# A change to a kernel

A Trainium2 kernel in Tile for eight cores. Each change is traced through the code before it is run; then its result is given, and at the end why.

## The inputs

From the reference program:

~~~python
kernel_name = 'mk_audio_tower_d1_tok_audfeat768_r4_4eade9'
~~~

The reference program's inputs, by name, type and shape, before any split over the cores:

~~~text
x: bfloat16 [128, 125, 192]
L0_tok_gamma: bfloat16 [192]
L0_tok_beta: bfloat16 [192]
L0_tok_w: bfloat16 [192]
L0_tok_b: bfloat16 [1]
L0_attn_w_qkv: bfloat16 [192, 2304]
L0_attn_w_out: bfloat16 [768, 192]
L0_attn_b_out: bfloat16 [192]
L0_ffn_shared_gate: bfloat16 [192, 384]
L0_ffn_shared_up: bfloat16 [192, 384]
L0_ffn_shared_down: bfloat16 [384, 192]
L0_ffn_routed_gate: bfloat16 [3, 192, 384]
L0_ffn_routed_up: bfloat16 [3, 192, 384]
L0_ffn_routed_down: bfloat16 [3, 384, 192]
L0_ffn_router_w: bfloat16 [192, 3]
L0_ffn_routing_bias: bfloat16 [3]
~~~

## The kernel

This version passes the check below. Parts that the changes do not touch are left out, as marked.

~~~python
import numpy as np
import ml_dtypes
from contextlib import ExitStack
import concourse.bass as bass
import concourse.tile as tile
from concourse import mybir
BF = mybir.dt.bfloat16
F32 = mybir.dt.float32
I32 = mybir.dt.int32
ACT = mybir.ActivationFunctionType
ALU = mybir.AluOpType
AX = mybir.AxisListType
ET = mybir.EngineType
NB, NT, KP, D = 16, 125, 87, 192
H, DH, E, I = 12, 64, 3, 384
HP = H // 2
INNER = H * DH
BS = [4, 4, 4, 4]
NG = len(BS)
OB = [sum(BS[:g]) for g in range(NG)]
MB = max(BS)
PM = 116
def gt(g):
    return BS[g] * KP
def nch(g):
    return -(-gt(g) // PM)
def cn(g):
    return -(-gt(g) // nch(g))
def c0(g, c):
    return min(c * cn(g), gt(g) - cn(g))
EPS = 1e-5
BIG = 1e26
TAB = "exp_and_others"
TAB0 = "natural_log_exp_and_others"
def input_shard_spec():
    return {"x": (("core_a", "core_b", "hbm"), None, None)}
def kernel(tc, ins, outs):
# ... lines 38 to 46 left out
    with ExitStack() as es:
        cp = es.enter_context(tc.sbuf_pool(name="const", bufs=1))
        wk = es.enter_context(tc.sbuf_pool(name="work", bufs=2))
        pp = es.enter_context(tc.psum_pool(name="ps", bufs=8))
        es.enter_context(tc.manual_schedule(engines={ET.PE, ET.Activation, ET.DVE, ET.Pool}))
        TT = nc.vector.tensor_tensor
        STT = nc.vector.scalar_tensor_tensor
        TS = nc.vector.tensor_scalar
        MM = nc.tensor.matmul
        def ps(dtype=F32):
            return pp.tile([128, 512 if dtype == F32 else 1024], dtype, name="bank", tag="bank")
        dma = nc.sync.dma_start
        cb = cp.tile([128, 128 + KP], BF, name="cb")
        tri = cp.tile([128, NT], F32, name="tri")
        x_sb = cp.tile([128, NB, D], BF, name="x_sb")
        gb = cp.tile([128, 3, D], BF, name="gb")
        b0 = cp.tile([128, 1], BF, name="b0")
        xv = x[:, :, :].rearrange("b n d -> n b d")
        def load_x(g):
            dma(out=x_sb[:NT, OB[g]:OB[g] + BS[g], :], in_=xv[:, OB[g]:OB[g] + BS[g], :])
        hb = BS[0] // 2
        dma(out=x_sb[:NT, 0:hb, :], in_=xv[:, 0:hb, :])
        dma(out=x_sb[:NT, hb:BS[0], :], in_=xv[:, hb:BS[0], :])
        dma(out=gb[:, 0, :], in_=ins["L0_tok_gamma"][:].partition_broadcast(128))
        dma(out=gb[:, 1, :], in_=ins["L0_tok_w"][:].partition_broadcast(128))
        dma(out=cb[:, :], in_=cb_d[:, :])
        dma(out=tri[:, :], in_=tri_d[:, :])
        dma(out=gb[:, 2, :], in_=ins["L0_tok_beta"][:].partition_broadcast(128))
        dma(out=b0[:, :], in_=ins["L0_tok_b"][:].partition_broadcast(128))
        load_x(1)
        wqkv = cp.tile([128, 2, 3 * INNER], BF, name="wqkv")
        dma(out=wqkv[:, 0, :], in_=ins["L0_attn_w_qkv"][0:128, :])
        dma(out=wqkv[64:128, 1, :], in_=ins["L0_attn_w_qkv"][128:192, :])
# ... lines 80 to 83 left out
        dma(out=x_sb[NT:NT + 1, :, :], in_=ins["L0_attn_b_out"][:].partition_broadcast(NB).unsqueeze(0))
        wo = cp.tile([128, HP, D], BF, name="wo")
        dma(out=wo[:, :, :], in_=ins["L0_attn_w_out"][:, :].rearrange("(a p) d -> p a d", p=128))
        rw = cp.tile([128, 3, E], BF, name="rw")
        rwd = ins["L0_ffn_router_w"]
        dma(out=rw[:, 0, :], in_=rwd[0:128, :])
        dma(out=rw[0:64, 1, :], in_=rwd[128:192, :])
        dma(out=rw[64:128, 1, :], in_=rwd[0:64, :])
        dma(out=rw[:, 2, :], in_=rwd[64:192, :])
        rb = cp.tile([128, E], BF, name="rb")
        dma(out=rb[:, :], in_=ins["L0_ffn_routing_bias"][:].partition_broadcast(128))
        wgu = cp.tile([128, 2, 2, 4, I], BF, name="wgu")
# ... lines 96 to 102 left out
        wd = cp.tile([128, 4, 3, D], BF, name="wd")
        dma(out=wd[:, 0, :, :], in_=ins["L0_ffn_shared_down"][:, :].rearrange("(a p) d -> p a d", p=128))
        dma(out=wd[:, 1:4, :, :].rearrange("p e a d -> p (e a) d"),
            in_=ins["L0_ffn_routed_down"][:, :, :].rearrange("e (a p) d -> p (e a) d", p=128))
        ones = cp.tile([128, 1], BF, name="ones")
        P = cp.tile([128, NB, 2 * PM + KP], BF, name="P")
        V1 = [cp.tile([128, MB, H, DH + 1], BF, name=f"V{i}") for i in range(2)]
        zz = cp.tile([128, NB, H], F32, name="zz")
        am = cp.tile([128, 4], F32, name="am")
        fl = cp.tile([128, 1], F32, name="fl")
        epst = cp.tile([128, 1], F32, name="epst")
        nc.gpsimd.memset(epst[:, :], EPS)
        mhalf = cp.tile([128, MB], F32, name="mhalf")
        nmr = cp.tile([128, NB], F32, name="nmr")
        nc.gpsimd.memset(mhalf[:, :], -0.5)
        nc.gpsimd.memset(P[96:128, 0:BS[0], PM:PM + KP], 1.0)
        nc.vector.memset(wqkv[0:64, 1, :], 0.0)
        nc.vector.memset(V1[0][:, :, :, DH:], 1.0)
        warm = cp.tile([128, 512], BF, name="warm")
        nc.vector.memset(warm[:, :], 0.0)
        nc.gpsimd.memset(P[96:128, OB[1]:OB[2], PM:PM + KP], 1.0)
        nc.gpsimd.memset(V1[1][:, :, :, DH:], 1.0)
        nc.gpsimd.memset(ones[:, :], 1.0)
        nc.gpsimd.memset(fl[:, :], 0.0)
        nc.gpsimd.memset(P[:, 0:OB[1], PM + KP:], 0.0)
        nc.gpsimd.memset(P[96:128, OB[2]:, PM:PM + KP], 1.0)
        last = range(OB[NG - 1], NB)
        P3 = cp.tile([128, BS[-1], 7 * KP], BF, name="P3")
        def fills():
            nc.gpsimd.memset(P[:, :, 0:PM], 0.0)
            nc.gpsimd.memset(P[:, OB[1]:, PM + KP:], 0.0)
            nc.gpsimd.memset(P3[:, :, 0:3 * KP], 0.0)
            nc.gpsimd.memset(P3[:, :, 4 * KP:], 0.0)
            nc.gpsimd.memset(P3[96:128, :, 3 * KP:4 * KP], 1.0)
            nc.gpsimd.memset(wgu[64:128, 1, :, :, :].bitcast(F32), 0.0)
        nc.scalar.preload_act_table_set(TAB0)
        gw = cp.tile([128, D], F32, name="gw")
        junk = cp.tile([128, 2, D], F32, name="junk")
        bw = cp.tile([128, D], F32, name="bw")
        gj = cp.tile([128, D], F32, name="gj")
        gsum = cp.tile([128, 1], F32, name="gsum")
        bsum = cp.tile([128, 1], F32, name="bsum")
        csum = cp.tile([128, 1], F32, name="csum")
        xn = cp.tile([128, NB, D], BF, name="xn")
        rank = cp.tile([128, NB], F32, name="rank")
        sc = cp.tile([128, NB], F32, name="sc")
        rstd = cp.tile([128, NB], F32, name="rstd")
        mv = cp.tile([128, NB, 2], F32, name="mv")
        G = [dict() for _ in range(NG)]
        MC = max(nch(g) for g in range(NG))
        def rsqrt(o, var, tmp):
            nc.gpsimd.tensor_scalar(out=tmp, in0=var, scalar1=EPS, scalar2=None, op0=ALU.add)
            nc.gpsimd.tensor_tensor(out=o, in0=tmp, in1=mhalf[:o.shape[0], 0:o.shape[1]], op=ALU.pow)
        ticks = [0]
        due = {}
        def defer(d, f):
            due.setdefault(ticks[0] + d, []).append(f)
        def run(fs):
            for f in fs:
                ticks[0] += 1
                for q in due.pop(ticks[0], []):
                    q()
                f()
        def chain(fs, first=1, per=1):
            for i, f in enumerate(fs):
                defer(first + i // per, f)
        def flush():
            while due:
                ticks[0] += 1
                for q in due.pop(ticks[0], []):
                    q()
        def sel_a(g, per=1):
# ... lines 175 to 178 left out
            dot = wk.tile([128, MB], F32, name="dot")
            st = wk.tile([128, MB, 6], F32, name="st")
            t = wk.tile([128, 6, MB], F32, name="tsm")
            ib = wk.tile([128, MB], I32, name="ib")
            s3 = wk.tile([128, 3, MB], BF, name="s3")
# ... lines 184 to 186 left out
            def bn(i):
                nc.vector.bn_stats(out=st[:n, i, :], in_=x_sb[:n, bs[i], :])
            def ag(i):
                nc.vector.bn_aggr(out=mv[:n, bs[i], :], in_=st[:n, i, :])
            def dt(i):
                STT(out=junk[:n, i % 2], in0=x_sb[:n, bs[i], :], scalar=1.0, in1=gw[:n], op0=ALU.mult, op1=ALU.mult,
                    accum_out=dot[:n, i:i + 1])
            def acts():
                nc.scalar.activation(out=v, in_=var, func=ACT.Ln, bias=epst[:n, 0:1])
                nc.scalar.activation(out=y, in_=v, func=ACT.Exp, scale=-0.5)
            def sq():
                TT(out=y2, in0=y, in1=y, op=ALU.mult)
            def vy():
                STT(out=a, in0=var, scalar=EPS, in1=y2, op0=ALU.add, op1=ALU.mult)
            def wf():
                TS(out=a, in0=a, scalar1=-0.5, scalar2=1.5, op0=ALU.mult, op1=ALU.add)
            def yw():
                TT(out=y, in0=y, in1=a, op=ALU.mult)
            def shift():
                TS(out=ib[:n, 0:nb], in0=v.bitcast(I32), scalar1=1, scalar2=None, op0=ALU.arith_shift_right)
            def magic():
                TS(out=y.bitcast(I32), in0=ib[:n, 0:nb], scalar1=-1, scalar2=0x5f375a86, op0=ALU.mult, op1=ALU.add)
            def ve():
                TS(out=v, in0=var, scalar1=EPS, scalar2=None, op0=ALU.add)
            def cen():
                STT(out=u, in0=mean, scalar=gsum[:n, 0:1], in1=dot[:n, 0:nb], op0=ALU.mult, op1=ALU.add)
            def uy():
                TT(out=u, in0=u, in1=y, op=ALU.mult)
            def fin():
                TT(out=r, in0=u, in1=a, op=ALU.mult)
            def rs():
                TT(out=rstd[:n, gs], in0=y, in1=a, op=ALU.mult)
            def nm():
                STT(out=nmr[:n, gs], in0=mean, scalar=-1.0, in1=rstd[:n, gs], op0=ALU.mult, op1=ALU.mult)
            def sc1():
                TS(out=s3[:n, 0, 0:nb], in0=r, scalar1=csum[:n, 0:1], scalar2=None, op0=ALU.add)
                TS(out=sc[:n, gs], in0=r, scalar1=csum[:n, 0:1], scalar2=None, op0=ALU.add)
            def sc2():
                TT(out=s3[:n, 1, 0:nb], in0=sc[:n, gs], in1=s3[:n, 0, 0:nb], op=ALU.subtract)
                TT(out=v, in0=sc[:n, gs], in1=s3[:n, 0, 0:nb], op=ALU.subtract)
            def sc3():
                TT(out=s3[:n, 2, 0:nb], in0=v, in1=s3[:n, 1, 0:nb], op=ALU.subtract)
            def norm():
                for b in bs:
                    if g == 0:
                        nc.scalar.activation(out=xn[:n, b, :], in_=x_sb[:n, b, :], func=ACT.Identity,
                                             scale=rstd[:n, b:b + 1], bias=nmr[:n, b:b + 1])
                    else:
                        nc.gpsimd.tensor_scalar(out=xn[:n, b, :], in0=x_sb[:n, b, :], scalar1=rstd[:n, b:b + 1],
                                                scalar2=nmr[:n, b:b + 1], op0=ALU.mult, op1=ALU.add)
            def weights():
                nc.gpsimd.tensor_tensor(out=gw[:], in0=gb[:, 0, :], in1=gb[:, 1, :], op=ALU.mult)
                nc.gpsimd.tensor_tensor(out=bw[:], in0=gb[:, 2, :], in1=gb[:, 1, :], op=ALU.mult)
            def bias():
                nc.scalar.activation(out=gj[:], in_=gw[:], func=ACT.Copy, scale=-1.0, accum_out=gsum[:])
                nc.scalar.activation(out=gj[:], in_=bw[:], func=ACT.Copy, accum_out=bsum[:])
            def both(*f):
                return lambda: [q() for q in f]
            B = lambda i: (lambda: bn(i))
            A = lambda i: (lambda: ag(i))
            T = lambda i: (lambda: dt(i))
# ... lines 248 to 260 left out
            fs += [both(sq, cen), vy, both(wf, uy), both(rs, fin), nm, both(sc1, norm), sc2, sc3]
            chain(fs, per=per)
        def sel_b(g):
            bs = range(OB[g], OB[g] + BS[g])
            n = NT
            s3 = G[g]["s3"]
            if g == 0:
                sr = [ps() for _ in bs]
                row = lambda i: sr[i][:n, 0:n]
            else:
                sr = [ps() for _ in range(-(-BS[g] // 4))]
                row = lambda i: sr[i // 4][:n, (i % 4) * n:(i % 4 + 1) * n]
            for i, b in enumerate(bs):
                for k in range(3):
                    MM(row(i), lhsT=s3[:n, k, i:i + 1].to_broadcast([n, n]), rhs=ident[:n, :n], start=(k == 0), stop=(k == 2))
            jk = wk.tile([128, 2, NT], BF, name="jk")
            def rk(b, i):
                STT(out=jk[:n, i % 2], in0=row(i), scalar=sc[:n, b:b + 1], in1=tri[:n],
                    op0=ALU.subtract, op1=ALU.is_gt, accum_out=rank[:n, b:b + 1])
            def oh(b):
                TS(out=P[:n, b, PM:PM + KP], in0=iota[:n], scalar1=rank[:n, b:b + 1], scalar2=None, op0=ALU.is_equal)
                if g == NG - 1:
                    nc.gpsimd.tensor_copy(out=P3[:n, b - OB[g], 3 * KP:4 * KP], in_=P[:n, b, PM:PM + KP])
            for i, b in enumerate(bs):
                rk(b, i)
                if i > 0:
                    oh(b - 1)
            oh(bs[-1])
        def sel_c(g):
            n = NT
            T = gt(g)
            G[g]["xnT"] = xnT = wk.tile([128, 2, MB * KP], BF, name="xnT")
            for k in range(2):
                gx = ps()
                for i in range(BS[g]):
                    b = OB[g] + i
                    MM(gx[:, i * KP:(i + 1) * KP], lhsT=xn[:n, b, k * 64:k * 64 + 128], rhs=P[:n, b, PM:PM + KP],
                       start=True, stop=True)
                if k == 0 or g > 0:
                    nc.scalar.copy(out=xnT[:, k, 0:T], in_=gx[:, 0:T])
                else:
                    nc.vector.tensor_copy(out=xnT[:, k, 0:T], in_=gx[:, 0:T])
        def alloc_qkv(g):
            G[g]["qT"] = wk.tile([128, HP, MB * KP], BF, name="qT")
            G[g]["kT"] = wk.tile([128, HP, MB * KP], BF, name="kT")
            G[g]["oT"] = wk.tile([128, HP, MB * KP], BF, name="oT", bufs=3)
        def qk_unit(g, p):
            xnT = G[g]["xnT"]
            T = gt(g)
            for j in range(2):
                t = ps()
                e0 = j * INNER + p * 128
                for k in range(2):
                    MM(t[:, 0:T], lhsT=wqkv[:, k, e0:e0 + 128], rhs=xnT[:, k, 0:T], start=(k == 0), stop=(k == 1))
                if j == 0:
                    nc.scalar.copy(out=G[g]["qT"][:, p, 0:T], in_=t[:, 0:T])
                else:
                    (nc.scalar.copy if p % 2 else nc.vector.tensor_copy)(out=G[g]["kT"][:, p, 0:T], in_=t[:, 0:T])
        def v_unit(g, b):
            xnT = G[g]["xnT"]
            bs = slice(b * KP, (b + 1) * KP)
            for j in range(2):
                t = ps()
                e0 = 2 * INNER + j * 384
                for k in range(2):
                    MM(t[:KP, 0:384], lhsT=xnT[:, k, bs], rhs=wqkv[:, k, e0:e0 + 384], start=(k == 0), stop=(k == 1))
                nc.scalar.copy(out=V1[g % 2][:KP, b, j * 6:(j + 1) * 6, 0:DH],
                               in_=t[:KP, 0:384].rearrange("p (h d) -> p h d", h=6))
        def qkv_units(g):
            alloc_qkv(g)
            return [lambda p=p: qk_unit(g, p) for p in range(HP)] + [lambda b=b: v_unit(g, b) for b in range(BS[g])]
        def at_r(g, u, mx=False):
# ... lines 333 to 336 left out
            def scores(T, a, bb, start):
                for j in range(3):
                    for par in range(2):
                        r = slice(par * 64, par * 64 + 64)
                        MM(T[par][:KP, j * KP:(j + 1) * KP], lhsT=a[r, hf * 3 + j, bs], rhs=bb[r, hf * 3 + j, bs],
                           start=start, stop=True, skip_group_check=not start)
            if mx:
                S = [ps(), ps()]
                scores(S, qT, kT, True)
                nm = wk.tile([128, 2, 3], BF, name="nm", bufs=1)
# ... lines 347 to 349 left out
            T = [ps(), ps()]
# ... lines 351 to 356 left out
            at = wk.tile([128, 2, w], BF, name="at", bufs=4)
# ... lines 358 to 360 left out
        def at_c(g, u):
            at = G[g]["at", u]
            b, hf = divmod(u, 2)
            O = ps()
            for j in range(3):
                for par in range(2):
                    i = 2 * j + par
                    MM(O[:KP, i * (DH + 1):(i + 1) * (DH + 1)], lhsT=at[:KP, par, j * KP:(j + 1) * KP],
                       rhs=V1[g % 2][:KP, b, hf * 6 + i, :], start=True, stop=True)
            if hf == 0:
                G[g]["o", b] = wk.tile([128, H, DH], BF, name="o", bufs=3)
            Ov = O[:KP, 0:6 * (DH + 1)].rearrange("p (h d) -> p h d", h=6)
            hs = slice(hf * 6, hf * 6 + 6)
            z = zz[:KP, OB[g] + b, hs]
            nc.vector.reciprocal(out=z, in_=Ov[:, :, DH])
            ob = G[g]["o", b]
            defer(1, lambda: TT(out=ob[:KP, hs, :], in0=Ov[:, :, 0:DH], in1=z.unsqueeze(2).to_broadcast([KP, 6, DH]), op=ALU.mult))
        def at_x(g, b):
            o = G[g]["o", b]
            tp = ps(BF)
            for p in range(HP):
                nc.tensor.transpose(tp[:, p * 88:p * 88 + KP], in_=o[:KP, 2 * p:2 * p + 2, :].rearrange("p h d -> p (h d)"),
                                    identity=ident[:KP, :KP])
            nc.scalar.copy(out=G[g]["oT"][:, :, b * KP:(b + 1) * KP], in_=tp[:, 0:HP * 88].rearrange("p (a n) -> p a n", a=HP)[:, :, 0:KP])
        def alloc_ffn(g):
            G[g]["h"] = wk.tile([128, MC, D], F32, name="h", bufs=3)
            G[g]["hn"] = wk.tile([128, MC, 2 * D], BF, name="hn")
            G[g]["hnT"] = wk.tile([128, 3, MB * KP], BF, name="hnT")
            G[g]["lp"] = None
        def wout(g, c):
            n = cn(g)
            hp = ps()
            hs = hp[:n, 0:D]
            if g == NG - 1:
                bl = list(range(BS[g]))
                pl = lambda b: P3[:NT + 1, b, 3 * KP - b * KP + c:3 * KP - b * KP + c + nch(g) * (n - 1) + 1:nch(g)]
                ol = lambda p: G[g]["oT"][:, p, c:c + nch(g) * (n - 1) + 1:nch(g)]
            else:
                t0 = c0(g, c)
                bl = list(range(t0 // KP, (t0 + n - 1) // KP + 1))
                pl = lambda b: P[:NT + 1, OB[g] + b, PM + t0 - b * KP:PM + t0 - b * KP + n]
                ol = lambda p: G[g]["oT"][:, p, t0:t0 + n]
            for i, b in enumerate(bl):
                MM(hs, lhsT=pl(b), rhs=x_sb[:NT + 1, OB[g] + b, :], start=(i == 0), stop=False)
            for p in range(HP):
                MM(hs, lhsT=ol(p), rhs=wo[:, p, :], start=False, stop=(p == HP - 1))
            st = wk.tile([128, 6], F32, name="st2")
            nc.vector.bn_stats(out=st[:n, :], in_=hs)
            nc.scalar.copy(out=G[g]["h"][:n, c, :], in_=hs)
            m2 = wk.tile([128, 4], F32, name="m2", bufs=3)
            def stat():
                nc.vector.bn_aggr(out=m2[:n, 0:2], in_=st[:n, :])
                rsqrt(m2[:n, 2:3], m2[:n, 1:2], m2[:n, 3:4])
                if g == NG - 1:
                    nc.gpsimd.tensor_scalar(out=m2[:n, 3:4], in0=m2[:n, 0:1], scalar1=m2[:n, 2:3], scalar2=-1.0,
                                            op0=ALU.mult, op1=ALU.mult)
            G[g]["m2", c] = m2
            if g == NG - 1:
                chain([stat, lambda: ln_a(g, c), lambda: ln_b(g, c)])
            else:
                chain([stat, lambda: None, lambda: None, lambda: ln_a(g, c), lambda: ln_b(g, c)])
        def ln_a(g, c):
            n = cn(g)
            h, m2 = G[g]["h"], G[g]["m2", c]
            hf = wk.tile([128, D], F32, name="hf", bufs=3)
            outs2 = [hf[:n, :], G[g]["hn"][:n, c, 0:D]]
            if g == NG - 1:
                nc.scalar.activation(out=outs2.pop(0), in_=h[:n, c, :], func=ACT.Identity, scale=m2[:n, 2:3], bias=m2[:n, 3:4])
            for o in outs2:
                TS(out=o, in0=h[:n, c, :], scalar1=m2[:n, 0:1], scalar2=m2[:n, 2:3], op0=ALU.subtract, op1=ALU.mult)
            G[g]["hf", c] = hf
        def ln_b(g, c):
            n = cn(g)
            hn, hf = G[g]["hn"], G[g]["hf", c]
            (nc.vector if g == NG - 1 else nc.gpsimd).tensor_tensor(out=hn[:n, c, D:], in0=hf[:n], in1=hn[:n, c, 0:D], op=ALU.subtract)
        def tr(g, c):
            n = cn(g)
            hn, hnT = G[g]["hn"], G[g]["hnT"]
            tp = ps(BF)
            for k in range(3):
                nc.tensor.transpose(tp[:, k * PM:k * PM + n], in_=hn[:n, c, k * 128:(k + 1) * 128], identity=ident[:n, :n])
            nc.scalar.copy(out=hnT[:, :, c0(g, c):c0(g, c) + n], in_=tp[:, 0:3 * PM].rearrange("p (k n) -> p k n", k=3)[:, :, 0:n])
        def router(g):
            n = cn(g)
            NCH = nch(g)
            hnT = G[g]["hnT"]
            lp = ps()
            for c in range(NCH):
                for k in range(3):
                    MM(lp[:n, c * E:(c + 1) * E], lhsT=hnT[:, k, c0(g, c):c0(g, c) + n], rhs=rw[:, k, :],
                       start=(k == 0), stop=(k == 2))
            r = wk.tile([128, 4, MC, E], F32, name="r")[:, :, 0:NCH, :]
            m = wk.tile([128, 2, MC, 1], F32, name="m")[:, :, 0:NCH, :]
            TT(out=r[:n, 0], in0=lp[:n, 0:NCH * E].rearrange("p (c e) -> p c e", c=NCH),
               in1=rb[:n].unsqueeze(1).to_broadcast([n, NCH, E]), op=ALU.add)
            nc.scalar.activation(out=r[:n, 1], in_=r[:n, 0], func=ACT.Exp, scale=-1.0)
            G[g]["cw"] = cw = wk.tile([128, MC, E], F32, name="cw")[:, 0:NCH, :]
            kp = r[:n, 2]
            chain([
                lambda: TS(out=r[:n, 1], in0=r[:n, 1], scalar1=1.0, scalar2=None, op0=ALU.add),
                lambda: nc.vector.reciprocal(out=r[:n, 0], in_=r[:n, 1]),
                lambda: nc.vector.tensor_reduce(out=m[:n, 0], in_=r[:n, 0], axis=AX.X, op=ALU.min),
                lambda: TT(out=r[:n, 1], in0=r[:n, 0], in1=m[:n, 0].to_broadcast([n, NCH, E]), op=ALU.not_equal),
                lambda: TT(out=m[:n, 1], in0=r[:n, 1, :, 1:2], in1=r[:n, 1, :, 2:3], op=ALU.mult),
                lambda: (TS(out=kp[:, :, 0:1], in0=m[:n, 1], scalar1=-1.0, scalar2=1.0, op0=ALU.mult, op1=ALU.add),
                         STT(out=kp[:, :, 1:2], in0=m[:n, 1], scalar=1.0, in1=r[:n, 1, :, 2:3], op0=ALU.add, op1=ALU.subtract),
                         nc.vector.tensor_copy(out=kp[:, :, 2:3], in_=r[:n, 1, :, 2:3])),
                lambda: TT(out=r[:n, 1], in0=kp, in1=r[:n, 0], op=ALU.mult),
                lambda: nc.vector.tensor_reduce(out=m[:n, 0], in_=r[:n, 1], axis=AX.X, op=ALU.add),
                lambda: nc.vector.reciprocal(out=m[:n, 1], in_=m[:n, 0]),
                lambda: TS(out=r[:n, 3], in0=r[:n, 1], scalar1=0.5, scalar2=None, op0=ALU.mult),
                lambda: TT(out=cw[:n], in0=r[:n, 3], in1=m[:n, 1].to_broadcast([n, NCH, E]), op=ALU.mult)])
        def gu_units(g):
            G[g]["hT"] = hT = wk.tile([128, 4, 3, MB * KP], BF, name="hT")
            T = gt(g)
            hnT = G[g]["hnT"]
            def unit(e, it):
                q = []
                for j in range(2):
                    q.append(ps())
                    for k in range(2):
                        MM(q[j][:, 0:T], lhsT=wgu[:, k, j, e, it * 128:(it + 1) * 128], rhs=hnT[:, k, 0:T],
                           start=(k == 0), stop=(k == 1))
                th = wk.tile([128, MB * KP], F32, name="th", bufs=3)
                sg = wk.tile([128, MB * KP], BF, name="sg", bufs=3)
                nc.scalar.activation(out=th[:, 0:T], in_=q[0][:, 0:T], func=ACT.Tanh, scale=0.5)
                if g == NG - 1:
                    pool = 2 if it == 0 and e < 3 else 1
                else:
                    pool = (0, 2, 1)[it] if e == 3 else (0, 2, 2)[it]
                if pool:
                    us = wk.tile([128, MB * KP], BF, name="us", bufs=3)
                    nc.scalar.copy(out=us[:, 0:T], in_=q[1][:, 0:T])
                def fin():
                    if pool == 2:
                        nc.gpsimd.tensor_tensor(out=hT[:, e, it, 0:T], in0=us[:, 0:T], in1=sg[:, 0:T], op=ALU.mult)
                    elif pool:
                        TT(out=hT[:, e, it, 0:T], in0=us[:, 0:T], in1=sg[:, 0:T], op=ALU.mult)
                    else:
                        TT(out=hT[:, e, it, 0:T], in0=q[1][:, 0:T], in1=sg[:, 0:T], op=ALU.mult)
                defer(1, lambda: STT(out=sg[:, 0:T], in0=th[:, 0:T], scalar=1.0, in1=q[0][:, 0:T], op0=ALU.add, op1=ALU.mult))
                defer(2, fin)
            return [lambda e=e, it=it: unit(e, it) for e in range(4) for it in range(3)]
        def dn_units(g):
            hT, h, cw = G[g]["hT"], G[g]["h"], G[g]["cw"]
            n = cn(g)
            y = wk.tile([128, MC, D + 2], BF, name="y")
            def unit(c):
                dn = [ps(), ps()]
                for e in range(4):
                    for it in range(3):
                        MM(dn[e // 2][:n, (e % 2) * D:(e % 2 + 1) * D], lhsT=hT[:, e, it, c0(g, c):c0(g, c) + n],
                           rhs=wd[:, e, it, :], start=(it == 0), stop=(it == 2))
                a = wk.tile([128, D], F32, name="a", bufs=4)
                def acc(e):
                    STT(out=(y[:n, c, 0:D] if e == 3 else a[:n]), in0=dn[e // 2][:n, (e % 2) * D:(e % 2 + 1) * D],
                        scalar=(cw[:n, c, e - 1:e] if e else 0.5), in1=(a[:n] if e else h[:n, c, :]),
                        op0=ALU.mult, op1=ALU.add)
                if g == NG - 2:
                    nc.scalar.activation(out=a[:n], in_=dn[0][:n, 0:D], func=ACT.Copy, scale=0.5)
                    defer(1, lambda: nc.gpsimd.tensor_tensor(out=a[:n], in0=a[:n], in1=h[:n, c, :], op=ALU.add))
                    for e in range(1, 4):
                        defer(e + 1, lambda e=e: acc(e))
                    return
                acc(0)
                for e in range(1, 4):
                    defer(e, lambda e=e: acc(e))
            us = [lambda c=c: unit(c) for c in range(nch(g))]
            return us + [lambda: defer(5, lambda: send(g, y))]
        ov = out[:, :, :].rearrange("b k d -> (b k) d").rearrange("(r t) d -> t r d", r=8)
        def store(g, c, ev):
            s = c * cn(g) - c0(g, c)
            t0 = OB[g] * KP + c0(g, c)
            dma(out=ov[t0 + s:t0 + cn(g)], in_=ev[s:cn(g), :, 0:D])
        def send(g, y):
            ev = [wk.tile([128, 8, D + 2], BF, name=f"ev{c}") for c in range(nch(g))]
            es2 = ExitStack()
            cc = es2.enter_context(tc.collective(replica_groups=[list(range(8))],
                                                 shared_outs=[e[:cn(g), :, 0:D] for e in ev], sems=1))
            (recv,) = cc.sems
            inc = 0
            for c in range(nch(g)):
                inc += cc.remote_dma_broadcast_einops(ev[c][:cn(g), :, 0:D], y[:cn(g), c, 0:D], remote_sem=recv,
                                                      repeat="R p f -> S p R f")
            def rest():
                cc.wait_inc(recv, inc, acquire=[e[:cn(g), :, 0:D] for e in ev])
                es2.close()
                for c in range(nch(g)):
                    store(g, c, ev[c])
            defer(8, rest)
        def finish(g):
            hT, h = G[g]["hT"], G[g]["h"]
            n, k = cn(g), nch(g)
            w = k * D + 2
            y = wk.tile([128, k * D + 2], BF, name="yl", bufs=1)
            ev = G[g]["ev"] = cp.tile([128, 8, k * D + 2], BF, name="evl")
            a = [wk.tile([128, D], F32, name=f"al{c}", bufs=1) for c in range(k)]
            es2 = ExitStack()
            cc = []
            def flag():
                zf = zz[:KP].rearrange("p b h -> p (b h)")
                nc.vector.tensor_reduce(out=am[:KP, 0:1], in_=zf, axis=AX.X, op=ALU.max)
                nc.vector.tensor_reduce(out=am[:KP, 1:2], in_=zf, axis=AX.X, op=ALU.min)
                chain([lambda: (TS(out=am[:KP, 2:3], in0=am[:KP, 0:1], scalar1=BIG, scalar2=None, op0=ALU.is_lt),
                                TS(out=am[:KP, 3:4], in0=am[:KP, 1:2], scalar1=1.0 / BIG, scalar2=None, op0=ALU.is_gt)),
                       lambda: TT(out=am[:KP, 2:3], in0=am[:KP, 2:3], in1=am[:KP, 3:4], op=ALU.mult),
                       lambda: TS(out=fl[:KP], in0=am[:KP, 2:3], scalar1=-1.0, scalar2=1.0, op0=ALU.mult, op1=ALU.add),
                       lambda: nc.vector.tensor_copy(out=y[:PM, k * D:], in_=fl[:PM].to_broadcast([PM, 2]))])
            op = {}
            def down(e, c, its=(0, 1, 2)):
                dn = op[e, c] = op[e, c] if (e, c) in op else ps()
                for it in its:
                    MM(dn[:n, 0:D], lhsT=hT[:, e, it, c0(g, c):c0(g, c) + n], rhs=wd[:, e, it, :], start=(it == 0), stop=(it == 2))
                if its[-1] < 2:
                    return
                if e < 2:
                    t = wk.tile([128, D], F32, name="td", bufs=4)
                    nc.scalar.activation(out=t[:n], in_=dn[:n, 0:D], func=ACT.Copy, scale=G[g]["cw"][:n, c, 0:1] if e else 0.5)
                    defer(1, lambda: nc.gpsimd.tensor_tensor(out=a[c][:n], in0=t[:n], in1=(a[c][:n] if e else h[:n, c, :]), op=ALU.add))
                    return
                STT(out=(y[:n, c * D:(c + 1) * D] if e == 3 else a[c][:n]), in0=dn[:n, 0:D],
                    scalar=G[g]["cw"][:n, c, e - 1:e], in1=a[c][:n], op0=ALU.mult, op1=ALU.add)
            def enter():
                cc.append(es2.enter_context(tc.collective(replica_groups=[list(range(8))], shared_outs=[ev[:n]], sems=1)))
            def send():
                inc = cc[0].remote_dma_broadcast_einops(ev[:n], y[:n, :], remote_sem=cc[0].sems[0], repeat="R p f -> S p R f")
                cc[0].wait_inc(cc[0].sems[0], inc, acquire=[ev[:n]])
                es2.close()
                t0 = OB[g] * KP
                dma(out=out[:, :, :].rearrange("b k d -> (b k) d").rearrange("(r t) d -> r t d", r=8)[:, t0:t0 + gt(g), :]
                    .rearrange("r (p c) d -> p r (c d)", c=k), in_=ev[:n, :, 0:k * D])
            dn = [[lambda e=e, c=c: down(e, c) for c in range(k)] for e in range(3)]
            dn.append([lambda c=c, its=its: down(3, c, its) for its in ((0, 1), (2,)) for c in range(k)])
            return flag, enter, send, dn
        def att(g, mx=False):
            nu = 2 * BS[g]
            def step(u):
                if u % 2 == 1 and u >= 3:
                    at_x(g, u // 2 - 1)
                if u == 6 and g < NG - 1:
                    wout(g, 0)
                at_c(g, u)
                if u + 2 < nu:
                    at_r(g, u + 2, mx)
            return [lambda u=u: step(u) for u in range(nu)]
        def post(g):
            ws = [lambda c=c: wout(g, c) for c in range(0 if g == NG - 1 else 1, nch(g))]
            return [lambda: at_x(g, BS[g] - 1)] + ws + [lambda c=c: tr(g, c) for c in range(nch(g))] + ([lambda: router(g)] if g < NG - 1 else [])
        def merge(a, b, ins=(), at=()):
            na, nb = len(a), len(b)
            r = []
            i = k = 0
            for j in range(nb + 1):
                while k < len(ins) and at[k] <= j:
                    r.append(ins[k])
                    k += 1
                while i < na and (2 * i + 1) * nb <= 2 * j * na:
                    r.append(a[i])
                    i += 1
                if j < nb:
                    r.append(b[j])
            return r + a[i:] + list(ins[k:])
# ... lines 623 to 629 left out
        run([lambda: sel_a(1, 2)] + q0[:7] + [lambda: None, lambda: sel_b(1)] + q0[7:] + [lambda: sel_c(1), fills])
        nop = lambda: None
        run([lambda: at_r(0, 0), lambda: at_r(0, 1)])
        gu = dn = []
        L = [[], [1, 2, 4, 5, 7, 9, 11], [1, 2, 4, 5, 7, 9, 11], [1, 2, 3, 4, 5, 6, 7]]
        for g in range(NG):
            alloc_ffn(g)
            pre = [lambda: sel_a(g + 2, 2 if g == 0 else 1)] if g + 2 < NG else []
            sel = [lambda: sel_b(g + 2), lambda: sel_c(g + 2)] if g + 2 < NG else []
            qk = qkv_units(g + 1) if g + 1 < NG else []
            if g + 1 == NG - 1:
                vs = qk[7:]
                qk = qk[:7]
            elif g == NG - 1:
                qk = vs
            gu = gu_units(g - 1) if g > 0 else []
            late = []
            if g == NG - 1:
                gu, late = gu[:8], gu[8:]
            if g == 0:
                Q = qk[:8] + sel[:1] + qk[8:] + [nop] + sel[1:]
            else:
                Q = dn[:1] + qk[:1] + dn[1:2] + qk[1:2] + dn[2:] + qk[2:] + gu[:6] + sel[:1] + gu[6:10] + sel[1:] + gu[10:]
            nxt = [lambda: at_r(g + 1, 0), lambda: at_r(g + 1, 1)] if g + 1 < NG else []
            run(pre + merge(att(g), Q, post(g - 1) if g > 0 else (), L[g]) + nxt)
            dn = dn_units(g - 1) if 0 < g < NG - 1 else []
        gl = NG - 1
        dl = dn_units(gl - 1)
        run(merge([], late + dl, post(gl), [1, 3, 4, 4, 5, 6, 7]))
        gu = gu_units(NG - 1)
        flag, enter, send_last, dn = finish(NG - 1)
        seq = gu[0:2] + [lambda: router(NG - 1)] + gu[2:6] + dn[0][0:2] + gu[6:7] + [flag] + dn[0][2:] + gu[7:8]
        seq += dn[1][0:1] + gu[8:9] + dn[1][1:] + [enter] + gu[9:11] + dn[2][0:1] + gu[11:12] + dn[2][1:] + dn[3] + [send_last]
        run(seq)
        flush()
        bp = ps()
        MM(bp[:1, 0:8], lhsT=ones[:cn(NG - 1), 0:1], rhs=G[NG - 1]["ev"][:cn(NG - 1), :, gt(NG - 1) // cn(NG - 1) * D:gt(NG - 1) // cn(NG - 1) * D + 1].rearrange("p r o -> p (r o)"),
           start=True, stop=True)
        bad = cp.tile([1, 1], mybir.dt.int32, name="bad")
        nbf = cp.tile([1, 1], F32, name="nbf")
        nc.vector.tensor_reduce(out=nbf[:], in_=bp[:1, 0:8], axis=AX.X, op=ALU.add)
        nc.vector.tensor_copy(out=bad[:], in_=nbf[:])
        nbad = nc.values_load(bad[:1, :1], min_val=0, max_val=8 * 128)
        def fb_att(g):
            alloc_ffn(g)
            return [lambda: at_r(g, 0, True), lambda: at_r(g, 1, True)] + att(g, True) + [nop, nop] + sum([[f, nop, nop] for f in post(g) + ([lambda: router(g)] if g == NG - 1 else [])], [nop] * 6)
        with tc.If(nbad > 0):
            for g in range(NG):
                sel_c(g)
                for stage in (qkv_units, fb_att, gu_units):
                    run(stage(g))
                    flush()
                if g < NG - 1:
                    run(dn_units(g))
                else:
                    flag, enter, send_last, dn = finish(g)
                    run([flag] + [lambda: None] * 5 + [enter] + sum(dn, []) + [send_last])
                flush()
~~~

## The check

Each version is built for the chip and then run in the instruction-level simulator with its race detector on. The run must end, and the outputs must be finite and agree with the reference within bounds. A version can fail by a data race, a semaphore race, a deadlock, NaN or inf, wrong values, a read of memory that it has not written, or a refusal by the build. The simulator fills memory that was never written with NaN and refuses most reads of bytes that still belong to an earlier tile. Tile gives a tile its slot at its first write; tiles of one tag take their slots in the order in which the code first writes them, while other ready work may be reordered; a deadlock over slots is found when the kernel is built.

## Change 1, to the kernel above

~~~diff
--- before.py
+++ after.py
@@ -127,7 +127,7 @@
         nc.gpsimd.memset(P[:, 0:OB[1], PM + KP:], 0.0)
         nc.gpsimd.memset(P[96:128, OB[2]:, PM:PM + KP], 1.0)
         last = range(OB[NG - 1], NB)
-        P3 = cp.tile([128, BS[-1], 7 * KP], BF, name="P3")
+        P3 = cp.tile([128, 3, 7 * KP], BF, name="P3")
         def fills():
             nc.gpsimd.memset(P[:, :, 0:PM], 0.0)
             nc.gpsimd.memset(P[:, OB[1]:, PM + KP:], 0.0)
@@ -279,7 +279,7 @@
                     op0=ALU.subtract, op1=ALU.is_gt, accum_out=rank[:n, b:b + 1])
             def oh(b):
                 TS(out=P[:n, b, PM:PM + KP], in0=iota[:n], scalar1=rank[:n, b:b + 1], scalar2=None, op0=ALU.is_equal)
-                if g == NG - 1:
+                if g == NG - 1 and b - OB[g] < 3:
                     nc.gpsimd.tensor_copy(out=P3[:n, b - OB[g], 3 * KP:4 * KP], in_=P[:n, b, PM:PM + KP])
             for i, b in enumerate(bs):
                 rk(b, i)
@@ -391,10 +391,10 @@
             n = cn(g)
             hp = ps()
             hs = hp[:n, 0:D]
-            if g == NG - 1:
-                bl = list(range(BS[g]))
-                pl = lambda b: P3[:NT + 1, b, 3 * KP - b * KP + c:3 * KP - b * KP + c + nch(g) * (n - 1) + 1:nch(g)]
-                ol = lambda p: G[g]["oT"][:, p, c:c + nch(g) * (n - 1) + 1:nch(g)]
+            if g == NG - 1 and c < 2:
+                bl = list(range((2 * n - 1) // KP + 1))
+                pl = lambda b: P3[:NT + 1, b, 3 * KP - b * KP + c:3 * KP - b * KP + c + 2 * (n - 1) + 1:2]
+                ol = lambda p: G[g]["oT"][:, p, c:c + 2 * (n - 1) + 1:2]
             else:
                 t0 = c0(g, c)
                 bl = list(range(t0 // KP, (t0 + n - 1) // KP + 1))
@@ -407,7 +407,7 @@
             st = wk.tile([128, 6], F32, name="st2")
             nc.vector.bn_stats(out=st[:n, :], in_=hs)
             nc.scalar.copy(out=G[g]["h"][:n, c, :], in_=hs)
-            m2 = wk.tile([128, 4], F32, name="m2", bufs=3)
+            m2 = wk.tile([128, 4], F32, name="m2", bufs=4)
             def stat():
                 nc.vector.bn_aggr(out=m2[:n, 0:2], in_=st[:n, :])
                 rsqrt(m2[:n, 2:3], m2[:n, 1:2], m2[:n, 3:4])
@@ -416,7 +416,8 @@
                                             op0=ALU.mult, op1=ALU.mult)
             G[g]["m2", c] = m2
             if g == NG - 1:
-                chain([stat, lambda: ln_a(g, c), lambda: ln_b(g, c)])
+                stat()
+                chain([lambda: None, lambda: ln_a(g, c), lambda: ln_b(g, c)])
             else:
                 chain([stat, lambda: None, lambda: None, lambda: ln_a(g, c), lambda: ln_b(g, c)])
         def ln_a(g, c):
@@ -481,15 +482,15 @@
                     for k in range(2):
                         MM(q[j][:, 0:T], lhsT=wgu[:, k, j, e, it * 128:(it + 1) * 128], rhs=hnT[:, k, 0:T],
                            start=(k == 0), stop=(k == 1))
-                th = wk.tile([128, MB * KP], F32, name="th", bufs=3)
-                sg = wk.tile([128, MB * KP], BF, name="sg", bufs=3)
+                th = wk.tile([128, 4 * PM], F32, name="th", bufs=3)
+                sg = wk.tile([128, 4 * PM], BF, name="sg", bufs=3)
                 nc.scalar.activation(out=th[:, 0:T], in_=q[0][:, 0:T], func=ACT.Tanh, scale=0.5)
                 if g == NG - 1:
                     pool = 2 if it == 0 and e < 3 else 1
                 else:
                     pool = (0, 2, 1)[it] if e == 3 else (0, 2, 2)[it]
                 if pool:
-                    us = wk.tile([128, MB * KP], BF, name="us", bufs=3)
+                    us = wk.tile([128, 4 * PM], BF, name="us", bufs=3)
                     nc.scalar.copy(out=us[:, 0:T], in_=q[1][:, 0:T])
                 def fin():
                     if pool == 2:
@@ -526,7 +527,7 @@
                 for e in range(1, 4):
                     defer(e, lambda e=e: acc(e))
             us = [lambda c=c: unit(c) for c in range(nch(g))]
-            return us + [lambda: defer(5, lambda: send(g, y))]
+            return us + [lambda: defer(4, lambda: send(g, y))]
         ov = out[:, :, :].rearrange("b k d -> (b k) d").rearrange("(r t) d -> t r d", r=8)
         def store(g, c, ev):
             s = c * cn(g) - c0(g, c)
@@ -547,16 +548,56 @@
                 es2.close()
                 for c in range(nch(g)):
                     store(g, c, ev[c])
-            defer(8, rest)
+            defer(7 if g == NG - 2 else 8, rest)
         def finish(g):
-            hT, h = G[g]["hT"], G[g]["h"]
-            n, k = cn(g), nch(g)
-            w = k * D + 2
-            y = wk.tile([128, k * D + 2], BF, name="yl", bufs=1)
-            ev = G[g]["ev"] = cp.tile([128, 8, k * D + 2], BF, name="evl")
-            a = [wk.tile([128, D], F32, name=f"al{c}", bufs=1) for c in range(k)]
-            es2 = ExitStack()
-            cc = []
+            h, hnT = G[g]["h"], G[g]["hnT"]
+            n = cn(g)
+            W = [2 * n, n]
+            hf = wk.tile([128, 4, 3, MB * KP], BF, name="hT")[:, :, :, :].rearrange("p e i t -> p (e i t)")
+            hx = [hf[:, 0:24 * n].rearrange("p (f t) -> p f t", f=12), hf[:, 24 * n:36 * n].rearrange("p (f t) -> p f t", f=12)]
+            ys = [wk.tile([128, 2 * D], BF, name="y0", bufs=1), wk.tile([128, D + 2], BF, name="y1", bufs=1)]
+            ev = [wk.tile([128, 8, 2 * D], BF, name="evl0", bufs=1), wk.tile([128, 8, D + 2], BF, name="evl1", bufs=1)]
+            G[g]["ev"] = ev[1]
+            a = [wk.tile([128, D], F32, name=f"al{c}", bufs=1) for c in range(3)]
+            stacks = [ExitStack(), ExitStack()]
+            cc = {}
+            op = {}
+            ov2 = out[:, :, :].rearrange("b k d -> (b k) d").rearrange("(r t) d -> r t d", r=8)
+            t0 = OB[g] * KP
+            def glu(i, f0, nf, pool):
+                w = W[i]
+                q = [ps(), ps()]
+                for j in range(2):
+                    for m in range(nf):
+                        e, it = divmod(f0 + m, 3)
+                        for k in range(2):
+                            MM(q[j][:, m * w:(m + 1) * w], lhsT=wgu[:, k, j, e, it * 128:(it + 1) * 128],
+                               rhs=hnT[:, k, i * 2 * n:i * 2 * n + w], start=(k == 0), stop=(k == 1))
+                w *= nf
+                th = wk.tile([128, 4 * PM], F32, name="th", bufs=3)[:, 0:w]
+                sg = wk.tile([128, 4 * PM], BF, name="sg", bufs=3)[:, 0:w]
+                us = wk.tile([128, 4 * PM], BF, name="us", bufs=3)[:, 0:w]
+                nc.scalar.activation(out=th, in_=q[0][:, 0:w], func=ACT.Tanh, scale=0.5)
+                nc.scalar.copy(out=us, in_=q[1][:, 0:w])
+                ho = hx[i][:, f0:f0 + nf, :].rearrange("p f w -> p (f w)")
+                defer(1, lambda: STT(out=sg, in0=th, scalar=1.0, in1=q[0][:, 0:w], op0=ALU.add, op1=ALU.mult))
+                defer(2, lambda: (nc.gpsimd if pool else nc.vector).tensor_tensor(out=ho, in0=us, in1=sg, op=ALU.mult))
+            def down(e, c, its=(0, 1, 2), pool=False):
+                dn = op[e, c] = op[e, c] if (e, c) in op else ps()
+                i, cs = (0, slice(c * n, (c + 1) * n)) if c < 2 else (1, slice(0, n))
+                for it in its:
+                    MM(dn[:n, 0:D], lhsT=hx[i][:, 3 * e + it, cs], rhs=wd[:, e, it, :], start=(it == 0), stop=(it == 2))
+                if its[-1] < 2:
+                    return
+                w = G[g]["cw"][:n, c, e - 1:e] if e else 0.5
+                r = a[c][:n] if e else h[:n, c, :]
+                o = a[c][:n] if e < 3 else ys[i][:n, (c % 2) * D:(c % 2 + 1) * D]
+                if pool:
+                    t = wk.tile([128, D], F32, name="td", bufs=2)
+                    nc.scalar.activation(out=t[:n], in_=dn[:n, 0:D], func=ACT.Copy, scale=w)
+                    defer(1, lambda: nc.gpsimd.tensor_tensor(out=o, in0=t[:n], in1=r, op=ALU.add))
+                else:
+                    STT(out=o, in0=dn[:n, 0:D], scalar=w, in1=r, op0=ALU.mult, op1=ALU.add)
             def flag():
                 zf = zz[:KP].rearrange("p b h -> p (b h)")
                 nc.vector.tensor_reduce(out=am[:KP, 0:1], in_=zf, axis=AX.X, op=ALU.max)
@@ -565,33 +606,24 @@
                                 TS(out=am[:KP, 3:4], in0=am[:KP, 1:2], scalar1=1.0 / BIG, scalar2=None, op0=ALU.is_gt)),
                        lambda: TT(out=am[:KP, 2:3], in0=am[:KP, 2:3], in1=am[:KP, 3:4], op=ALU.mult),
                        lambda: TS(out=fl[:KP], in0=am[:KP, 2:3], scalar1=-1.0, scalar2=1.0, op0=ALU.mult, op1=ALU.add),
-                       lambda: nc.vector.tensor_copy(out=y[:PM, k * D:], in_=fl[:PM].to_broadcast([PM, 2]))])
-            op = {}
-            def down(e, c, its=(0, 1, 2)):
-                dn = op[e, c] = op[e, c] if (e, c) in op else ps()
-                for it in its:
-                    MM(dn[:n, 0:D], lhsT=hT[:, e, it, c0(g, c):c0(g, c) + n], rhs=wd[:, e, it, :], start=(it == 0), stop=(it == 2))
-                if its[-1] < 2:
-                    return
-                if e < 2:
-                    t = wk.tile([128, D], F32, name="td", bufs=4)
-                    nc.scalar.activation(out=t[:n], in_=dn[:n, 0:D], func=ACT.Copy, scale=G[g]["cw"][:n, c, 0:1] if e else 0.5)
-                    defer(1, lambda: nc.gpsimd.tensor_tensor(out=a[c][:n], in0=t[:n], in1=(a[c][:n] if e else h[:n, c, :]), op=ALU.add))
-                    return
-                STT(out=(y[:n, c * D:(c + 1) * D] if e == 3 else a[c][:n]), in0=dn[:n, 0:D],
-                    scalar=G[g]["cw"][:n, c, e - 1:e], in1=a[c][:n], op0=ALU.mult, op1=ALU.add)
-            def enter():
-                cc.append(es2.enter_context(tc.collective(replica_groups=[list(range(8))], shared_outs=[ev[:n]], sems=1)))
-            def send():
-                inc = cc[0].remote_dma_broadcast_einops(ev[:n], y[:n, :], remote_sem=cc[0].sems[0], repeat="R p f -> S p R f")
-                cc[0].wait_inc(cc[0].sems[0], inc, acquire=[ev[:n]])
-                es2.close()
-                t0 = OB[g] * KP
-                dma(out=out[:, :, :].rearrange("b k d -> (b k) d").rearrange("(r t) d -> r t d", r=8)[:, t0:t0 + gt(g), :]
-                    .rearrange("r (p c) d -> p r (c d)", c=k), in_=ev[:n, :, 0:k * D])
-            dn = [[lambda e=e, c=c: down(e, c) for c in range(k)] for e in range(3)]
-            dn.append([lambda c=c, its=its: down(3, c, its) for its in ((0, 1), (2,)) for c in range(k)])
-            return flag, enter, send, dn
+                       lambda: nc.vector.tensor_copy(out=ys[1][:PM, D:], in_=fl[:PM].to_broadcast([PM, 2]))])
+            def enter(i):
+                cc[i] = stacks[i].enter_context(tc.collective(replica_groups=[list(range(8))], shared_outs=[ev[i][:n]], sems=1))
+            def send(i):
+                cc[i, 0] = cc[i].remote_dma_broadcast_einops(ev[i][:n], ys[i][:n, :], remote_sem=cc[i].sems[0], repeat="R p f -> S p R f")
+            def recv(i):
+                cc[i].wait_inc(cc[i].sems[0], cc[i, 0], acquire=[ev[i][:n]])
+                stacks[i].close()
+                if i == 0:
+                    dma(out=ov2[:, t0:t0 + 2 * n, :].rearrange("r (p c) d -> p r (c d)", c=2), in_=ev[0][:n, :, :])
+                else:
+                    dma(out=ov2[:, t0 + 2 * n:t0 + 3 * n, :].rearrange("r p d -> p r d"), in_=ev[1][:n, :, 0:D])
+            A = [lambda f=f: glu(0, 2 * f, 2, f in (1, 3)) for f in range(6)]
+            B = [lambda e=e: glu(1, 3 * e, 3, False) for e in range(4)]
+            dA = [[lambda e=e, c=c: down(e, c, pool=(e == 0 or (e == 1 and c == 0))) for c in range(2)] for e in range(4)]
+            dB = [lambda e=e: down(e, 2, pool=e < 2) for e in range(3)]
+            dB += [lambda: down(3, 2, (0, 1)), lambda: down(3, 2, (2,))]
+            return A, B, dA, dB, flag, enter, send, recv
         def att(g, mx=False):
             nu = 2 * BS[g]
             def step(u):
@@ -654,17 +686,19 @@
             run(pre + merge(att(g), Q, post(g - 1) if g > 0 else (), L[g]) + nxt)
             dn = dn_units(g - 1) if 0 < g < NG - 1 else []
         gl = NG - 1
+        R = lambda: router(gl)
+        W = [lambda c=c: wout(gl, c) for c in range(3)]
+        Tr = [lambda c=c: tr(gl, c) for c in range(3)]
+        run(late[:1] + W[:2] + [lambda: at_x(gl, BS[gl] - 1)] + late[1:2] + W[2:] + late[2:3] + Tr[:2] + late[3:])
+        A, B, dA, dB, flag, enter, lsend, recv = finish(gl)
         dl = dn_units(gl - 1)
-        run(merge([], late + dl, post(gl), [1, 3, 4, 4, 5, 6, 7]))
-        gu = gu_units(NG - 1)
-        flag, enter, send_last, dn = finish(NG - 1)
-        seq = gu[0:2] + [lambda: router(NG - 1)] + gu[2:6] + dn[0][0:2] + gu[6:7] + [flag] + dn[0][2:] + gu[7:8]
-        seq += dn[1][0:1] + gu[8:9] + dn[1][1:] + [enter] + gu[9:11] + dn[2][0:1] + gu[11:12] + dn[2][1:] + dn[3] + [send_last]
-        run(seq)
+        run(A[:1] + dl[:1] + A[1:2] + dl[1:2] + Tr[2:] + dl[2:] + A[2:3] + [R] + dA[0] + A[3:4] + [flag] + dA[1] + A[4:6]
+            + dA[2] + B[:1] + [lambda: enter(0)] + B[1:2] + dA[3] + [lambda: lsend(0)] + B[2:3] + dB[:1] + B[3:] + dB[1:2]
+            + [lambda: recv(0)] + dB[2:4] + [lambda: enter(1)] + dB[4:] + [lambda: lsend(1), lambda: recv(1)])
         flush()
         bp = ps()
-        MM(bp[:1, 0:8], lhsT=ones[:cn(NG - 1), 0:1], rhs=G[NG - 1]["ev"][:cn(NG - 1), :, gt(NG - 1) // cn(NG - 1) * D:gt(NG - 1) // cn(NG - 1) * D + 1].rearrange("p r o -> p (r o)"),
-           start=True, stop=True)
+        n = cn(gl)
+        MM(bp[:1, 0:8], lhsT=ones[:n, 0:1], rhs=G[gl]["ev"][:n, :, D:D + 1].rearrange("p r o -> p (r o)"), start=True, stop=True)
         bad = cp.tile([1, 1], mybir.dt.int32, name="bad")
         nbf = cp.tile([1, 1], F32, name="nbf")
         nc.vector.tensor_reduce(out=nbf[:], in_=bp[:1, 0:8], axis=AX.X, op=ALU.add)
@@ -676,12 +710,15 @@
         with tc.If(nbad > 0):
             for g in range(NG):
                 sel_c(g)
-                for stage in (qkv_units, fb_att, gu_units):
+                for stage in (qkv_units, fb_att):
                     run(stage(g))
                     flush()
                 if g < NG - 1:
+                    run(gu_units(g))
+                    flush()
                     run(dn_units(g))
                 else:
-                    flag, enter, send_last, dn = finish(g)
-                    run([flag] + [lambda: None] * 5 + [enter] + sum(dn, []) + [send_last])
+                    A, B, dA, dB, flag, enter, lsend, recv = finish(g)
+                    run([flag] + A + [nop] * 3 + sum(dA, []) + [nop, lambda: enter(0), lambda: lsend(0), lambda: recv(0)])
+                    run(B + [nop] * 3 + dB + [nop, lambda: enter(1), lambda: lsend(1), lambda: recv(1)])
                 flush()
~~~

### Trace

1. The hunks in order.
 - P3 shrinks from 4 to 3 batches, and `oh` copies only batches below 3.
 - `wout` for the last group takes a stride-2 path for c < 2 and the ordinary P path for c = 2.
 - Tag m2 goes to bufs=4; `stat()` runs at once for the last group.
 - Tiles th, sg and us widen to 4*PM = 464.
 - In `dn_units` the send is deferred 4 instead of 5, and `rest` 7 instead of 8 for group 2.
 - `finish` is rewritten: a new hT tile viewed as hx[0] and hx[1], tiles y0, y1, evl0, evl1, al0 to al2, td with bufs=2, two collectives, and closures `glu`, `down`, `flag`, `enter`, `send`, `recv`.
 - The tail order is replaced by two runs. The flag matmul reads `ev[1]` at column D.
 - The fallback branch calls the new closures.

2. Sizes. gt = 348, nch = 3, cn = 116, c0 = 0, 116, 232, W = [232, 116]. hT holds 4*3*348 = 4176 elements per partition; hx[0] takes 24*116 = 2784 and hx[1] ends at 36*116 = 4176. `glu(0, ...)` covers 2*232 = 464 columns, and `glu(1, ...)` covers 3*116 = 348. Both fit 512 fp32 of one bank and 464 of th. Closed.

3. Does the P3 index stay inside its 609 columns with the right tokens? For c < 2, `bl = list(range((2 * n - 1) // KP + 1))` is 231//87+1 = 3 batches. Column is 261 - 87b + c + 2j: b=0 gives 261 to 492, b=2 gives 87 to 318. The one-hot sits at 261 to 347, so token t = 2j+c selects t - 87b. For c = 2, t0 = 232 and batches 2 and 3 read P columns 174 to 289 and 87 to 202, inside 319, with zeros on both sides from `fills`. Row 125 stays 1.0 because `oh` writes only `[:n]` with n = 125. Batch 3 no longer needs P3.

4. Is oT ready for the early `W[:2]`? They read oT columns 0 to 231, so batches 0 to 2. `step(7)` issues `at_x(g, 2)`, before this run. `at_x(gl, 3)` comes before `W[2:]`. Fine.

5. Ticks of the first tail run: late0=1, W0=2, W1=3, at_x=4, late1=5, W2=6, late2=7, Tr0=8, Tr1=9, late3=10. `chain([lambda: None, ln_a, ln_b])` puts `ln_b` at +3: 5, 6 and 9. Tr0 at 8 and Tr1 at 9 follow theirs, and Tr2 is in the next run. hn is written before each transpose.

6. Ticks of the second tail run, restarting the count at 1; `dl` has 3 units and one closing lambda: A0=1, dl0=2, A1=3, dl1=4, Tr2=5, dl2=6, dl3=7, A2=8, R=9, dA[0]=10 and 11, A3=12, flag=13, dA[1]=14 and 15, A4=16, A5=17, dA[2]=18 and 19, B0=20, enter(0)=21, B1=22, dA[3]=23 and 24, lsend(0)=25, B2=26, dB0=27, B3=28, dB1=29, recv(0)=30, dB2=31, dB3=32, enter(1)=33, dB4=34, lsend(1)=35, recv(1)=36.

7. Does `defer(4, send)` still come after y is complete? dl2 at 6 defers `acc(3)` to 10; dl3 at 7 puts send at 11. `rest` is at 18, so that collective closes before `enter(0)` at 21. The order holds.

8. Is hx written before each `down`? `glu` stores at +2. dA[0] at 10 reads f 0 to 2, stored at 3 and 5. dA[1] at 14 reads f 3 to 5, stored by A2 at 10. dA[2] at 18 reads f 6 to 8; A4 stores f 8 at 18, and due entries run before the step. dA[3] at 23 follows A5's store at 19. B3 stores at 30, before dB3 at 32. Clean.

9. Is cw written before each `down` that reads it? `w = G[g]["cw"][:n, c, e - 1:e] if e else 0.5` reads cw for every e ≥ 1. `router` allocates cw at once but writes it only in the last entry of its `chain`. That list holds eleven lambdas: add 1, reciprocal, min, not_equal, mult of m, the triple on kp, mult, add-reduce, reciprocal, times 0.5, and `TT(out=cw[:n], ...)`. `chain` uses `defer(first + i // per, f)` with first=1, per=1, so entry i=10 falls 11 ticks after R: 9 + 11 = tick 20.

10. The readers: `down(1, 0)` at tick 14, `down(1, 1)` at 15, `down(2, 0)` at 18, `down(2, 1)` at 19. All four are issued before the write at 20. At tick 14 only the fifth chain entry, the mult into m, has been issued.

11. Could something close this gap? The earlier order had `router` at tick 3 and its first cw reader, dn[1][0], at tick 14; `run` pops due entries before the step, so cw was written at 14 exactly in time. The new list has only dA[0], A3 and flag between R and dA[1], four steps where ten are needed. `flush` comes only after the run, and no hunk changes `router`, `chain` or `run`. Dependencies are traced in code order, so no wait makes the reads follow the later write; the write would rather be held behind them.

12. What do the reads meet? cw is a fresh `wk` tile for group 3 with no write at tick 14, hence no slot of its own yet. Its two-slot tag served earlier groups, so those bytes belong to an older tile at best. The activation for `down(1, 0)` takes this as its scale pointer. That is a read of a tile never written.

13. Remaining places. Accumulators: dA[0] adds land at 11 and 12, before 14; dB1's add lands at 30, before dB2 at 31. lsend(0) at 25 follows both `down(3, ...)`. The flag copy into y1 lands at 17, before lsend(1). Output mapping `"r (p c) d -> p r (c d)"` with c=2 matches token 2p+c. evl0 and evl1 together hold 9248 bytes per partition, the same as evl before; other growth is small.

14. GpSimd operands in `down` and `glu` (t, a, h, us, sg, hx) are all SBUF, which fits the Trainium skill's PSUM rule that GpSimd cannot reach PSUM. In the fallback, `fb_att` runs the router and `flush` empties its chain before `finish`, so cw is ready there.

15. Weighing. The cw read ahead of its first write is certain on every schedule, because it is fixed in code order on the main path. No other fault was found in the printed lines. The forecast is a failure as a read of unwritten memory; a refusal already at build time or a NaN from the same read is the less likely label.

Verdict before the run: it reads memory that it has not written, or goes out of bounds (chance of passing: 4 in 100).

### Result

The version read memory that it had not written, or went out of bounds.

~~~text
concourse.bass_interp.WorkerFailure: Worker process crashed during simulation: 1 (exit code 1), 2 (exit code 1), 3 (exit code 1), 4 (exit code 1), 6 (exit code 1), 7 (exit code 1), 8 (exit code 1)
Worker 1 raised RuntimeError: Attempt to read data for sbuf tensor cw_2760 (id: 320) accessed memory that's potentially conflicting with
- cw_1725 (line 458, id: 183)
~~~

## Trying a fix

Steps 9 to 12 found this fault. cw_2760, id 320, is the last group's cw, read at ticks 14 to 19 although its write falls at tick 20; cw_1725, line 458, id 183, is the earlier tile whose bytes it meets. The write must come by tick 14; three chain entries per tick give tick 13.

~~~diff
--- before.py
+++ after.py
@@ -471,5 +471,5 @@
                 lambda: nc.vector.reciprocal(out=m[:n, 1], in_=m[:n, 0]),
                 lambda: TS(out=r[:n, 3], in0=r[:n, 1], scalar1=0.5, scalar2=None, op0=ALU.mult),
-                lambda: TT(out=cw[:n], in0=r[:n, 3], in1=m[:n, 1].to_broadcast([n, NCH, E]), op=ALU.mult)])
+                lambda: TT(out=cw[:n], in0=r[:n, 3], in1=m[:n, 1].to_broadcast([n, NCH, E]), op=ALU.mult)], per=3 if g == NG - 1 else 1)
         def gu_units(g):
             G[g]["hT"] = hT = wk.tile([128, 4, 3, MB * KP], BF, name="hT")
~~~

Entry 10 now falls 1 + 10 // 3 = 4 ticks after router, at tick 13, before down(1, 0) at 14. Entries keep their order, no tile grows, and the older cw slot has had its last readers. The two new collectives never got past this read in the simulator, so a race there could still show, but their sends follow the last writes of y0 and y1. A pass is likely. Chance of passing: 85 in 100.

The patched version passed the check.

The pass confirms that the `cw` write at tick 13 precedes its first reader at 14; the patched version was not run on a chip. The patch cures the fault by issuing the write before the reads. It gives up the one-entry-per-tick spacing of the last group's router chain; the other groups keep theirs. The fallback branch needs no mending, since `fb_att` is followed by `flush()` before `finish`.

## Why change 1 failed

The rule comes from the check: a tile gets its slot at its first write, and most reads of bytes still owned by an earlier tile are refused, the `cw` read among them. Before the change, ten steps between `router` and the first `cw` reader protected these lines. A chip would be harmed too: by the code, the reads are issued before any write of these weights, so stale bytes would scale the experts. Not run on a chip.

The trace in hindsight. The forecast was right. Steps 9 and 10 decided it, and step 11's comparison with the earlier order holds. One detail of step 8 is false: `A2` stores only f 4 and 5, while f 3 is stored by `A1` at 5, which is still before `dA[1]`, so the step's conclusion holds. The message bears out step 12 and settles the doubt left in step 15 between this refusal, a build refusal and NaN. The trace named no second fault, and the patched version showed none. Nothing decisive rested on left-out lines.

To carry over. When a software-pipelined tail is reordered, recount in ticks where the last entry of each deferred chain lands against the first step that reads its result, since tile tracking cannot order a read after a write that the code issues later.
